# A change to a kernel

A Trainium2 kernel in raw Bass. Each change is traced through the code before it is run; then its result is given, and at the end why.

## The inputs

From the reference program:

~~~python
kernel_name = 'mk_seq_preln_d4_jaxref_r8_fb8ea1'
~~~

The reference program's inputs, by name, type and shape:

~~~text
L0_attn_x: float32 [4, 1024, 128]
L0_attn_W_Q: float32 [128, 128]
L0_attn_W_K: float32 [128, 128]
L0_attn_W_V: float32 [128, 128]
L0_attn_W_O: float32 [128, 128]
L0_ffn_w_gate: float32 [128, 8]
L0_ffn_w_expert: float32 [128, 128]
L0_ffn_b_expert: float32 [128]
L1_attn_qkv_w: float32 [3072, 128]
L1_attn_z_w: float32 [1024, 128]
L1_attn_b_w: float32 [8, 128]
L1_attn_a_w: float32 [8, 128]
L1_attn_conv_w: float32 [3072, 1, 4]
L1_attn_dt_bias: float32 [8]
L1_attn_A_log: float32 [8]
L1_attn_norm_w: float32 [128]
L1_attn_out_w: float32 [128, 1024]
L1_ffn_Wqkv: float32 [6, 128, 3072]
L1_ffn_q_scale: float32 [6, 64]
L1_ffn_k_scale: float32 [6, 64]
L1_ffn_Wo: float32 [6, 1024, 128]
L1_ffn_ln_g: float32 [6, 128]
L1_ffn_ln_b: float32 [6, 128]
L1_ffn_W1: float32 [6, 128, 682]
L1_ffn_b1: float32 [6, 682]
L1_ffn_W2: float32 [6, 341, 128]
L1_ffn_b2: float32 [6, 128]
L2_ffn_gate_w: float32 [8, 128]
L2_ffn_w1: float32 [8, 256, 128]
L2_ffn_w2: float32 [8, 128, 256]
L2_ffn_w3: float32 [8, 256, 128]
L3_attn_Wq: float32 [128, 128]
L3_attn_Wk: float32 [128, 128]
L3_attn_Wv: float32 [128, 128]
L3_attn_Wb: float32 [128, 4]
L3_attn_conv_q_w: float32 [128, 4]
L3_attn_conv_k_w: float32 [128, 4]
L3_attn_conv_v_w: float32 [128, 4]
L3_attn_local_w: float32 [128, 7]
L3_attn_mid_w: float32 [128, 25]
L3_attn_r_w1: float32 [184, 368]
L3_attn_r_b1: float32 [368]
L3_attn_r_w2: float32 [368, 16]
L3_attn_r_b2: float32 [16]
L3_attn_mix_w: float32 [4, 32]
L3_attn_onorm_w: float32 [32]
L3_attn_Wo: float32 [128, 128]
L3_ffn_router_w: float32 [8, 128]
L3_ffn_router_b: float32 [8]
L3_ffn_expert_w: float32 [8, 128, 128]
L3_ffn_expert_b: float32 [8, 128]
~~~

## The kernel

This version passes the check below. Parts that the changes do not touch are left out, as marked.

~~~python
from contextlib import ExitStack
import numpy as np
import concourse.bass as bass
from concourse import mybir
F32 = mybir.dt.float32
U32 = mybir.dt.uint32
ACT = mybir.ActivationFunctionType
ALU = mybir.AluOpType
AX = mybir.AxisListType
ds = bass.ds
P = 128
BATCH = 4
BLOCKS = 8
TILES = BATCH * BLOCKS
SEQ = BLOCKS * P
G = 4
# ... lines 17 to 26 left out
    def sb(self, name, shape, dt=F32):
        return self.ctx.enter_context(self.nc.sbuf_tensor(f"{self.name}_{name}", shape, dt))
# ... lines 29 to 49 left out
        self.engine, self.sem, self.n = engine, sem, 0
# ... lines 51 to 56 left out
def flat(ap):
    return ap.rearrange("p a d -> p (a d)")
# ... lines 59 to 62 left out
        s = st.sems("loaded")
# ... lines 64 to 71 left out
def layernorm_stage(nc, X, XN, XNT, c):
    NGROUPS = TILES // LN_GROUP
    with Stage(nc, f"ln{nc.next_id()}") as st:
# ... lines 75 to 78 left out
        s = st.sems("stats_done aggr_done var_ready std_ready rstd_done xn_ready turned_ready xnt_done")
        with nc.Block(no_gpsimd_drain=True) as block:
            @block.vector
            def _(v):
# ... lines 83 to 93 left out
                def normalize(g):
                    r = slice(g * LN_GROUP, (g + 1) * LN_GROUP)
                    v.wait_ge(s["std_ready"], g + 1)
# ... lines 97 to 110 left out
            def _(a):
                for g in range(NGROUPS):
                    r = slice(g * LN_GROUP, (g + 1) * LN_GROUP)
                    a.wait_ge(s["var_ready"], g + 1)
                    a.activation(std[:, r], var[:, r], ACT.Sqrt).then_inc(s["std_ready"], 1)
                for n in range(TILES // G):
                    a.wait_ge(s["turned_ready"], n + 1)
                    a.activation(XNT[:, n * G * P:(n + 1) * G * P], turned[:, n % 4, :],
                                 ACT.Copy).then_inc(s["xnt_done"], 1)
# ... lines 120 to 159 left out
HG = 4
# ... lines 161 to 266 left out
def causal_heads(nc, st, X, XNT, c, WT, WOT, Qtok, Ktok, Vaug, pv):
# ... lines 268 to 272 left out
    part = st.sb("part", [P, 2, 4, HG])
# ... lines 274 to 288 left out
    with nc.Block(no_gpsimd_drain=True) as block:
# ... lines 290 to 429 left out
        def _(a):
            def split(b, n):
                key = ("qkv", b, n)
                a.wait_ge(s["slot_full"], plan.slot[key] + 1)
                for w, tok in enumerate((Qtok[:, b % 2], Ktok, Vaug[:, b % 2])):
                    last = a.activation(tok[:, 2 * n, :, 0:HD0],
                                        slot_of(key)[:, 0, w * P:(w + 1) * P].rearrange("p (h d) -> p h d", d=HD0),
                                        ACT.Copy)
                last.then_inc(s["slot_a"], 1)
            def keep(key, to):
                a.wait_ge(s["slot_full"], plan.slot[key] + 1)
                a.activation(to, slot_of(key).rearrange("p k n -> p (k n)"), ACT.Copy).then_inc(s["slot_a"], 1)
# ... lines 442 to 454 left out
            def take_sums(n, k):
                a.wait_ge(s["weighed"], n * ROUNDS0 + CHUNK_END[k] + 1)
                a.activation(sums[:, k, :], pv[:], ACT.Copy).then_inc(s["sums_out"], 1)
            def keep_ring(key, to):
                a.wait_ge(s["ring_full"], plan.ring[key] + 1)
                a.activation(to, ring_of(key), ACT.Copy).then_inc(s["ring_a"], 1)
# ... lines 461 to 500 left out
        def _(v):
            count = {"masked": 0, "rsum": 0}
            def split(b, n):
                key = ("qkv", b, n)
                v.wait_ge(s["slot_full"], plan.slot[key] + 1)
                for w, tok in enumerate((Qtok[:, b % 2], Ktok, Vaug[:, b % 2])):
# ... lines 507 to 509 left out
            def row_max(n, r, half):
# ... lines 511 to 523 left out
                for t, k, w, at in pieces:
                    to = Qtok[:, n // NGRP % 2, t, hs, MAX_ROW] if t < 4 else part[:, k, t - 4, 2 * half:2 * half + 2]
                    last = v.tensor_reduce(to, o[:, :, at:at + w], AX.X, ALU.max, negate=True)
                last.then_inc(s["slot_v"], 1)
            def join_max(n):
                v.wait_ge(s["slot_v"], plan.slot_read_v(("score", n, ROUNDS0 - 1, 1)))
                v.tensor_tensor(Qtok[:, n // NGRP % 2, 4:8, heads_of(n % NGRP, 0, HG), MAX_ROW], part[:, 0], part[:, 1],
# ... lines 531 to 570 left out
def l0_ffn_stage(nc, X, XNT, c, w_gate, w_expert, b_expert):
    with Stage(nc, "f0") as outer:
# ... lines 573 to 577 left out
            s = st.sems("loaded")
# ... lines 579 to 589 left out
        with Stage(nc, "f0s") as st:
            xs = st.sb("xs", [P, G * P])
# ... lines 592 to 603 left out
            s = st.sems("xs_ready logits_ready y_ready chosen shifted exps place_ready added chain")
            with nc.Fori(0, TILES // G) as i:
                with nc.Block(no_gpsimd_drain=True) as block:
                    @block.scalar
                    def _(a):
                        a.activation(xs[:], XNT[:, ds(i * G * P, G * P)], ACT.Copy).then_inc(s["xs_ready"], 1)
# ... lines 610 to 612 left out
                    def _(pe):
                        pe.wait_ge(s["xs_ready"], 1)
                        for j in range(G):
                            last = pe.matmul(logits[:, j, :], xs[:, j * P:(j + 1) * P], wg[:], start=True, stop=True)
                        last.then_inc(s["logits_ready"], 1)
                        for j in range(G):
                            pe.matmul(y[:, j, :], xs[:, j * P:(j + 1) * P], we[:], start=True, stop=False)
                            last = pe.matmul(y[:, j, :], c.ones[0:1, :], bias[:], start=False, stop=True)
                        last.then_inc(s["y_ready"], 1)
# ... lines 622 to 629 left out
                    def _(v):
                        step = Chain(v, s["chain"])
# ... lines 632 to 655 left out
                        v.wait_ge(s["y_ready"], 1)
# ... lines 657 to 660 left out
                        last.then_inc(s["added"], 1)
                        v.wait_ge(s["added"], 1)
                st.end_step()
HEADS1 = 8
TAPS = 4
RMS_EPS = 1e-6
LEVELS = [1, 2, 4, 8, 16, 32, 64]
def l1_gates_stage(nc, XNT, c, a_b_wT, dt_row, alog_row, g_all, beta_all):
    H = HEADS1
    with Stage(nc, "g1") as outer:
# ... lines 671 to 688 left out
        with Stage(nc, "g1s") as st:
            xs = st.sb("xs", [P, G * P])
# ... lines 691 to 693 left out
            s = st.sems("xs_ready a_ready b_ready th_ready mag_ready soft_ready done chain act_chain")
            with nc.Fori(0, TILES // G) as i:
                with nc.Block(no_gpsimd_drain=True) as block:
                    @block.scalar
                    def _(a):
                        a.activation(xs[:], XNT[:, ds(i * G * P, G * P)], ACT.Copy).then_inc(s["xs_ready"], 1)
                        step = Chain(a, s["act_chain"])
                        a.wait_ge(s["b_ready"], 1)
                        a.activation(th[:], pb[:], ACT.Tanh, scale=0.5).then_inc(s["th_ready"], 1)
                        a.wait_ge(s["mag_ready"], 1)
                        step(a.activation(mag[:], mag[:], ACT.Exp, scale=-1.0))
                        a.activation(mag[:], mag[:], ACT.Ln, bias=1.0).then_inc(s["soft_ready"], 1)
                    @block.tensor
                    def _(pe):
                        pe.wait_ge(s["xs_ready"], 1)
                        for j in range(G):
                            last = pe.matmul(pb[:, j, :], xs[:, j * P:(j + 1) * P], a_b_wT[:, H:2 * H], start=True, stop=True)
                        last.then_inc(s["b_ready"], 1)
                        for j in range(G):
                            pe.matmul(pa[:, j, :], xs[:, j * P:(j + 1) * P], a_b_wT[:, 0:H], start=True, stop=False)
# ... lines 714 to 716 left out
                    def _(v):
                        step = Chain(v, s["chain"])
# ... lines 719 to 730 left out
def l1_attention_stage(nc, X, XNT, c, d):
    H = HEADS1
    xnt4 = XNT[:].rearrange("p (b s) -> p b s", b=BATCH)
    with Stage(nc, "a1") as outer:
# ... lines 735 to 741 left out
        with Stage(nc, "a1c") as st:
            s = st.sems("loaded done")
            with nc.Block(no_gpsimd_drain=True) as block:
# ... lines 745 to 752 left out
                def _(v):
                    v.wait_ge(s["loaded"], 64)
                    v.tensor_scalar(half_norm[:, 1:2], half_norm[:, 0:1], 0.5, None, ALU.mult).then_inc(s["done"], 1)
# ... lines 756 to 766 stand in the diff
        xs = outer.sb("xs", [P, 2, G, P + TAPS - 1])
        eps = outer.sb("eps", [P, 1])
        with Stage(nc, "a1z") as st:
            s = st.sems("zeroed")
            with nc.Block(no_gpsimd_drain=True) as block:
                @block.vector
                def _(v):
# ... lines 774 to 776 left out
                    v.memset(hist[:, :, :, 0:TAPS - 1], 0.0)
# ... lines 778 to 781 left out
        with Stage(nc, "a1s") as st:
            delta_chunk_steps(nc, st, X, xnt4, c, d, w, raw_w, taps, half_norm, S, hist, g_all, beta_all, nb_all, XT, T64, xs,
                              eps, small)
SMALL = 5
BLOCK_PAIRS = ((0, 1), (2, 3))
def quarter(n):
    return slice(32 * n, 32 * n + 32)
# ... lines 789 to 795 stand in the diff
    ktok, vtok, AT, gatez = (st.sb(n, [P, 2, G, P]) for n in ("ktok", "vtok", "AT", "gatez"))
    N, Nc, lev = st.sb("N", four), st.sb("Nc", tiny), st.sb("lev", [P, SMALL, G, 32])
    T, XTc, Zt, Zt6 = st.sb("T", tiny), st.sb("XTc", tiny), st.sb("Zt", tiny), st.sb("Zt6", [P, G, 64])
    R, kS, u, uend = (st.sb(n, four) for n in ("R", "kS", "u", "uend"))
    o, osq, y, yT, newS = (st.sb(n, four) for n in ("o", "osq", "y", "yT", "newS"))
    bank = [st.ps(f"bank{n}", (P, G, P)) for n in range(8)]
    s = st.sems("xs_ready raw_ps raw_copied conv_ready hist_kept ga_ready sums_ps decays_ready dt_ps E_ready sb_ready "
# ... lines 803 to 811 stand in the diff
    def of_chunk(x, t):
        return x[:].rearrange("p (b t) h -> p b t h", b=G)[:, :, t % BLOCKS, t // BLOCKS]
    def weights(t):
        return w[:, t // BLOCKS % 2]
# ... lines 816 to 820 left out
    with nc.Block(no_gpsimd_drain=True) as block:
        @block.sync
        def _(sp):
            for n in range(HEADS1):
# ... lines 825 to 831 stand in the diff
                    sp.dma_start(taps[:, n % 2, k, :], d["L1_attn_conv_w"][at:at + P, :, :].rearrange("p a t -> p (a t)")
                                 ).then_inc(s["loaded"], 16)
                sp.dma_start(raw_w[:, 3, :], d["L1_attn_z_w"][n * P:(n + 1) * P, :]).then_inc(s["loaded"], 16)
                sp.dma_start(raw_w[:, 4, :], d["L1_attn_out_w"][:, n * P:(n + 1) * P]).then_inc(s["loaded"], 16)
        @block.tensor
        def _(pe):
            def turn_weights(n, part):
                if n is None:
                    return
                if part == 0:
                    pe.wait_ge(s["loaded"], 8 * 16 * (n + 1))
                    if n >= 1:
# ... lines 844 to 853 stand in the diff
                for b in range(G):
                    last = pe.matmul(out[:, b, :], lhs(b), rhs(b), start=True, stop=True)
                last.then_inc(sem, 1)
            def turn_four(out, src, sem):
                for b in range(G):
                    last = pe.transpose(out[:, b, :], src[:, b, :], c.ident)
                last.then_inc(sem, 1)
# ... lines 861 to 868 left out
            for step in range(steps):
# ... lines 870 to 897 left out
                def tx(n):
# ... lines 899 to 902 left out
                    if n < SMALL:
# ... lines 904 to 907 left out
                        if n == 1 and step % BLOCKS in (6, 7) and step // BLOCKS + 1 < HEADS1:
                            pe.wait_ge(s["w_ready"], 2 * (step // BLOCKS + 1) + step % BLOCKS - 5)
                        if n == 1 and e is not None:
                            pe.wait_ge(s["added"], e + 1)
# ... lines 912 to 924 left out
                    else:
                        pe.wait_ge(s["x5_ready"], q + 1)
                        for b in range(G):
# ... lines 928 to 951 stand in the diff
                        pe.wait_ge(s["s_used"], r)
                    pe.wait_ge(s["gatez_ready"], r + 1)
                    four_of(bank[5], lambda b: conv[:, r % 3, K, b, :], lambda b: S[:, b, :], s["kS_ps"])
                if e is not None:
                    pe.wait_ge(s["y_ready"], e + 1)
                    pe.wait_ge(s["E_ready"], min(step, CHUNKS))
# ... lines 958 to 969 stand in the diff
                    pe.wait_ge(s["xs_ready"], j + 1)
                    pe.wait_ge(s["w_ready"], 2 * (j // BLOCKS) + 2)
                    if q is not None:
                        pe.wait_ge(s["N_ready"], q + 1)
                    pe.matmul(flat(bank[0][:]), weights(j)[:, K_W, :], xs[:, j % 2, :, T0:], start=True,
                              stop=True).then_inc(s["raw_ps"], 1)
                if e is not None:
                    pe.wait_ge(s["yT_ready"], e + 1)
                    if q is not None or r is not None:
                        pe.wait_ge(s["x6_ready"], r + 1)
                    four_of(bank[4], lambda b: yT[:, b, :], lambda b: weights(e)[:, OUT_W, :], s["out_ps"])
                if r is not None:
                    pe.wait_ge(s["R_ready"], r + 1)
                    pe.wait_ge(s["x6_ready"], r + 1)
                    if r >= 1:
                        pe.wait_ge(s["yT_ready"], r)
# ... lines 986 to 988 left out
                if j is not None:
                    if q is not None:
                        pe.wait_ge(s["ktok_ready"], q + 1)
                    pe.matmul(flat(bank[3][:]), weights(j)[:, Q_W, :], xs[:, j % 2, :, T0:], start=True,
                              stop=True).then_inc(s["raw_ps"], 1)
                tx(1)
                if r is not None:
# ... lines 996 to 1001 stand in the diff
                    pe.wait_ge(s["qS_used"], r + 1)
                if r is not None and r % BLOCKS < BLOCKS - 1:
                    four_of(bank[6], lambda b: ktok[:, r % 2, b, :], lambda b: uend[:, b, :], s["s_ps"])
                tx(2)
                if j is not None:
                    pe.wait_ge(s["ga_ready"], j + 1)
                    if j >= 1:
# ... lines 1009 to 1026 stand in the diff
                        pe.wait_ge(s["o_done"], r + 1)
                    four_of(bank[5], lambda b: xs[:, q % 2, b, T0:], lambda b: weights(q)[:, Z_W, :], s["z_ps"])
                zt(6)
                if j is not None:
                    if r is not None:
                        pe.wait_ge(s["s_used"], r + 1)
                    if j >= 1:
                        pe.wait_ge(s["decays_ready"], j)
                    for n, m in enumerate((c.upto, c.after, c.ones)):
# ... lines 1036 to 1043 left out
        def _(a):
            def keep_weights(n, part):
                if n is None:
                    return
# ... lines 1048 to 1059 stand in the diff
                        a.wait_ge(s["out_ps"], BLOCKS * (n - 1))
# ... lines 1061 to 1067 stand in the diff
                j, q, r, e = phases(step)
                def evict_z(n):
                    if q is None:
# ... lines 1071 to 1074 left out
                    if n < 6:
                        a.activation(Zt[:], bank[1][:, :, 0:32], ACT.Copy).then_inc(s["zt_ready"], 1)
                    else:
                        a.activation(Zt6[64:P], bank[1][64:P, :, 0:64], ACT.Copy).then_inc(s["zt_ready"], 1)
# ... lines 1079 to 1085 stand in the diff
                if q is not None:
                    a.wait_ge(s["N_ready"], q + 1)
                    if q >= 1:
                        a.wait_ge(s["lev_ready"], q)
                    for n in range(4):
                        last = a.activation(Nc[quarter(n)], N[quarter(n), :, quarter(n)], ACT.Copy)
                    last.then_inc(s["Nc_ready"], 1)
                if e is not None:
                    a.wait_ge(s["yT_ps"], e + 1)
                    if e >= 1:
                        a.wait_ge(s["out_ps"], e)
                    a.activation(yT[:], bank[7][:], ACT.Copy).then_inc(s["yT_ready"], 1)
                if q is not None:
                    a.wait_ge(s["ktok_ps"], q + 1)
                    a.activation(ktok[:, q % 2], bank[3][:], ACT.Copy).then_inc(s["ktok_ready"], 1)
                keep_raw(0, 0)
# ... lines 1102 to 1107 stand in the diff
                        last = a.activation(osq[:, b, :], o[:, b, :], ACT.Square, accum_out=msq[:, b:b + 1])
                    last.then_inc(s["msq_ready"], 1)
                evict_z(3)
                if r is not None:
                    a.wait_ge(s["msq_ready"], r + 1)
                    a.activation(std[:], msq[:], ACT.Sqrt, scale=1.0 / P, bias=eps[:]).then_inc(s["std_ready"], 1)
# ... lines 1114 to 1120 left out
                if q is not None:
                    a.wait_ge(s["vtok_ps"], q + 1)
                    a.activation(vtok[:, q % 2], bank[3][:], ACT.Copy).then_inc(s["vtok_ready"], 1)
                if q is not None:
# ... lines 1125 to 1127 left out
                    a.activation(T64[quarter(0), :, 0:32], T[quarter(0)], ACT.Copy)
                    a.activation(T64[quarter(1), :, 32:64], T[quarter(1)], ACT.Copy).then_inc(s["T64a_ready"], 1)
                evict_z(5)
                if q is not None:
                    a.wait_ge(s["t_ps"], LT * q + 5)
                    a.activation(T64[quarter(1), :, 0:32], bank[2][quarter(1), :, 0:32], ACT.Copy).then_inc(s["T64b_ready"], 1)
                    a.wait_ge(s["z_ps"], q + 1)
                    a.activation(gatez[:, q % 2], bank[5][:], ACT.Tanh, scale=0.5).then_inc(s["tanh_ready"], 1)
# ... lines 1136 to 1143 left out
        def _(g):
            for step in range(steps):
                j, q, r, e = phases(step)
# ... lines 1147 to 1153 stand in the diff
                        g.tensor_copy(xs[:, j % 2, :, T0:], xnt4[:, :, 0:P]).then_inc(s["xs_ready"], 1)
                    else:
                        g.tensor_copy(xs[:, j % 2], xnt4[:, :, at - T0:at + P]).then_inc(s["xs_ready"], 1)
                if r is not None:
                    if r >= 1:
                        g.wait_ge(s["s_used"], r)
                    g.wait_ge(s["decays_ready"], r + 1)
                    g.tensor_tensor(newS[:], S[:], spread(decays[:, r % 3, 2, :], P), ALU.mult).then_inc(s["newS_ready"], 1)
# ... lines 1162 to 1175 left out
                if j is not None:
# ... lines 1177 to 1179 left out
                        g.wait_ge(s["N_ready"], j)
                    g.tensor_tensor(Estrict[:], E[:], sb[:], ALU.mult).then_inc(s["strict_ready"], 1)
                    if j >= 1:
# ... lines 1183 to 1189 stand in the diff
                            g.memset(hist[:, :, :, 0:T0], 0.0).then_inc(s["hist_kept"], 1)
        @block.vector
        def _(v):
            chain = Chain(v, s["chain"])
            ident = small[:, SMALL:SMALL + 1, :].broadcast_to(tiny)
            for step in range(steps):
# ... lines 1196 to 1198 left out
                    beta = spread(of_chunk(beta_all, r), P)
                    decay = [spread(decays[:, r % 3, n, :], P) for n in range(2)]
                def convolve(n, first, end):
# ... lines 1202 to 1210 stand in the diff
                                                      in1=into, op0=ALU.mult, op1=ALU.add)
                        if i < T0 - 1:
                            chain(last)
                        else:
                            last.then_inc(s["conv_ready"], 1)
# ... lines 1216 to 1234 left out
                if r is not None:
                    v.wait_ge(s["kS_ps"], r + 1)
                    chain(v.tensor_tensor(kS[:], bank[5][:], decay[0], ALU.mult))
# ... lines 1238 to 1252 left out
                if e is not None:
                    v.wait_ge(s["out_ps"], e + 1)
                    mine = X[:].rearrange("p (b t) d -> p b t d", b=G)[:, :, e % BLOCKS, :]
                    v.tensor_tensor(mine, bank[4][:], mine, ALU.add).then_inc(s["added"], 1)
                if r is not None:
# ... lines 1258 to 1262 left out
                    if r >= 1:
                        v.wait_ge(s["msq_ready"], r)
                    v.tensor_tensor(o[:], bank[6][:], decay[0], ALU.mult).then_inc(s["qS_used"], 1)
                grow(1)
                convolve(0, 0, 1)
                if r is not None:
# ... lines 1269 to 1271 left out
                    if r % BLOCKS < BLOCKS - 1:
                        v.wait_ge(s["s_ps"], r + 1 - r // BLOCKS)
                        v.wait_ge(s["newS_ready"], r + 1)
                        v.tensor_tensor(S[:], bank[6][:], newS[:], ALU.add).then_inc(s["s_used"], 1)
                    else:
                        v.wait_ge(s["newS_ready"], r + 1)
                        v.memset(S[:], 0.0).then_inc(s["s_used"], 1)
                grow(2)
                convolve(0, 1, T0)
# ... lines 1281 to 1284 left out
                convolve(1, 0, 2)
                grow(4)
                convolve(1, 2, T0)
                if q is not None:
                    v.wait_ge(s["x_ps"], LX * q + 5)
                    for lo, hi in BLOCK_PAIRS:
                        last = v.tensor_copy(XT[quarter(lo), slot, :, quarter(hi)], bank[4][quarter(lo), :, 0:32])
                    last.then_inc(s["x5_ready"], 1)
# ... lines 1293 to 1304 stand in the diff
                    v.tensor_tensor(y[:], y[:], spread(rstd[:], P), ALU.mult).then_inc(s["y_ready"], 1)
            v.wait_ge(s["added"], CHUNKS)
    st.end_step()
DEPTH = 6
HEADSW = 16
HDW = 64
INNER = HEADSW * HDW
# ... lines 1312 to 1320 left out
def l1_ffn_stage(nc, X, padded, XNT, c, d):
    Y = padded[:, 1:TILES + 1, :]
    with Stage(nc, "w") as outer:
        rope = outer.sb("rope", [P, 4, BLOCKS + 1, HDW])
        scaled = outer.sb("scaled", [P, 4, BLOCKS + 1, HDW])
# ... lines 1326 to 1336 left out
            s = st.sems("loaded")
# ... lines 1338 to 1346 left out
        with nc.Fori(0, DEPTH) as l:
            with Stage(nc, "wl") as st:
# ... lines 1349 to 1351 left out
                with nc.Block(no_gpsimd_drain=True) as block:
                    @block.sync
                    def _(sp):
# ... lines 1355 to 1367 left out
                        for n, (k0, k1) in enumerate(PIECES):
# ... lines 1369 to 1377 left out
                    def _(pe):
                        pe.wait_ge(s["rows_loaded"], 32)
                        pe.matmul(flat(pr[:]), c.ones[0:1, :], qk_rows[:].rearrange("a n d -> a (n d)"), start=True,
                                  stop=True).then_inc(s["rows_ps"], 1)
                    @block.vector
                    def _(v):
# ... lines 1384 to 1386 left out
                        for n in range(2):
                            v.tensor_tensor(scaled[:, 2 * n], rope[:, 2 * n],
                                            qks[:, n:n + 1, :].broadcast_to([P, BLOCKS + 1, HDW]), ALU.mult)
                            for k in range(2):
                                o, p = k * 32, 32 - k * 32
                                v.tensor_tensor(scaled[:, 2 * n + 1, :, o:o + 32], rope[:, 2 * n + 1, :, o:o + 32],
                                                qks[:, n:n + 1, p:p + 32].broadcast_to([P, BLOCKS + 1, 32]), ALU.mult)
                st.end_step()
            with Stage(nc, "wa") as st:
                window_attention_steps(nc, st, padded, XNT, c, scaled, band, has_prev, shifts, wqkv, wo)
            with Stage(nc, "wf") as st:
                geglu_steps(nc, st, Y, c, shifts, w1, w2, b1, gb)
        with Stage(nc, "wx") as st:
            s = st.sems("added")
            with nc.Block(no_gpsimd_drain=True) as block:
                @block.vector
                def _(v):
                    v.tensor_tensor(X[:], X[:], Y, ALU.add).then_inc(s["added"], 1)
                    v.wait_ge(s["added"], 1)
            st.end_step()
def window_attention_steps(nc, st, Y, XNT, c, scaled, band, has_prev, shifts, wqkv, wo):
# ... lines 1408 to 1415 left out
    rot, part = (XNT[:, n * 2 * INNER:(n + 1) * 2 * INNER].rearrange("p (n h d) -> p n h d", n=2, d=HDW)
# ... lines 1417 to 1431 left out
    s = st.sems("y_copied xsT_ps xsT_ready q_ps k_ps v_ps v_ready v_moved sq_q sq_k k_norm_in q_norm_in k_root q_root k_rnorm q_rnorm "
                "q_part k_part q_sum q_rot k_sum k_rot qT_ps kT_ps qT_ready kT_ready kT_kept scores_ps "
                "sc_ready max_ready less_max probs_ready total_in total_ready pT_ps pT_ready o_ps o_ready "
                "oT_ps oT_ready out_ps added zeroed")
    Q, K = 0, 1
    bank = {Q: 0, K: 2}
# ... lines 1438 to 1441 left out
    def pipeline_step(block, k, u, last_step, turn_in=None, project=None, score=None, attend=None):
# ... lines 1443 to 1459 left out
        def _(g):
# ... lines 1461 to 1472 left out
            if project is not None:
                for n, (part_in, summed, rnorm_in, done) in enumerate((("k_part", "k_sum", "k_rnorm", "k_rot"),
# ... lines 1475 to 1477 left out
                    g.tensor_tensor(rot[:, at], rot[:, at], part[:, at], ALU.add).then_inc(s[summed], 1)
# ... lines 1479 to 1492 left out
        def _(a):
# ... lines 1494 to 1500 left out
            if attend is not None:
# ... lines 1502 to 1505 left out
                a.activation(flat(pc[:]), flat(sc[:]), ACT.Exp, scale=QK_SCALE).then_inc(s["probs_ready"], 1)
# ... lines 1507 to 1512 left out
            if attend is not None:
# ... lines 1514 to 1516 left out
                a.activation(flat(pT[:]), two_banks(back, 0), ACT.Copy).then_inc(s["pT_ready"], 1)
            if turn_in is not None:
# ... lines 1519 to 1521 left out
                a.activation(xsT[:, u, :], back[:, 1, 0:P], ACT.Copy).then_inc(s["xsT_ready"], 1)
            if project is not None:
# ... lines 1524 to 1526 left out
                a.activation(v_all[:, w, :], two_banks(front, bank[K]), ACT.Copy).then_inc(s["v_ready"], 1)
# ... lines 1528 to 1530 left out
                a.activation(kT[:, w, :, WINDOW:KEYS],
                             front[:, bank[K]:bank[K] + 2, :].rearrange("p k (h n) -> p (k h) n", n=P),
                             ACT.Copy).then_inc(s["kT_ready"], 1)
            if attend is not None:
                a.wait_ge(s["oT_ps"], k + 1)
                a.activation(flat(oT[:]), two_banks(back, 0), ACT.Copy).then_inc(s["oT_ready"], 1)
# ... lines 1537 to 1540 left out
            if project is not None:
                a.wait_ge(s["qT_ps"], k + 1)
                a.activation(qT[:, w], front[:, bank[Q]:bank[Q] + 2, :].rearrange("p k (h n) -> p (k h) n", n=P),
                             ACT.Copy).then_inc(s["qT_ready"], 1)
        @block.tensor
        def _(pe):
# ... lines 1547 to 1560 left out
            if attend is not None:
                pe.wait_ge(s["probs_ready"], k + 1)
                if k >= 1:
                    pe.wait_ge(s["added"], k)
# ... lines 1565 to 1629 left out
            if attend is not None:
# ... lines 1631 to 1633 left out
                last.then_inc(s["out_ps"], 1)
        @block.vector
        def _(v):
# ... lines 1637 to 1661 left out
            def add_out(n, count):
                mine = Y[:, ds(n + 1, 1), :].rearrange("p a d -> p (a d)")
                v.wait_ge(s["out_ps"], count)
                v.tensor_tensor(mine, back[:, 0, 0:P], mine, ALU.add).then_inc(s["added"], 1)
# ... lines 1666 to 1697 left out
            if attend is not None and k == last_step:
                add_out(attend, k + 1)
                v.wait_ge(s["added"], k + 1)
    with nc.Block(no_gpsimd_drain=True) as block:
# ... lines 1702 to 1707 left out
        def _(v):
# ... lines 1709 to 1713 left out
            v.memset(Y[:, TILES + 1:TILES + 3, :], 0.0).then_inc(s["added"], 1)
            v.wait_ge(s["added"], 1)
# ... lines 1716 to 1734 left out
def geglu_steps(nc, st, Y, c, shifts, w1, w2, b1, gb):
# ... lines 1736 to 1745 left out
    s = st.sems("ones_set shifted stats_done aggr_done var_ready std_ready rstd_done xn_ready xn_ps xnT_ready a_ps g_ps "
                "gate_ready hid_ready out_ps added")
    with nc.Block(no_gpsimd_drain=True) as block:
# ... lines 1749 to 1755 left out
        def _(a):
            def root(i):
                a.wait_ge(s["var_ready"], i + 1)
                a.activation(std[:], var[:], ACT.Sqrt).then_inc(s["std_ready"], 1)
# ... lines 1760 to 1780 left out
        def _(pe):
# ... lines 1782 to 1810 left out
            def narrow(i, js):
                pe.wait_ge(s["hid_ready"], 3 * i + 3)
                if i >= 2:
                    pe.wait_ge(s["added"], i - 1)
# ... lines 1815 to 1819 left out
                if js[-1] == G - 1:
                    last.then_inc(s["out_ps"], 1)
# ... lines 1822 to 1840 left out
        def _(v):
# ... lines 1842 to 1852 left out
            def normalize(i):
                v.wait_ge(s["std_ready"], i + 1)
# ... lines 1855 to 1862 left out
            def multiply(i, n):
# ... lines 1864 to 1867 left out
                if i >= 2:
                    v.wait_ge(s["out_ps"], i - 1)
# ... lines 1870 to 1874 left out
            def accumulate(i):
                v.wait_ge(s["out_ps"], i + 1)
                v.tensor_tensor(Y[:, tiles_of(i), :], outp[:, i % 2], Y[:, tiles_of(i), :], ALU.add).then_inc(s["added"], 1)
# ... lines 1878 to 1890 left out
            v.wait_ge(s["added"], GROUPS)
    st.end_step()
COS_EPS = 1e-8
def l2_attention_stage(nc, X, XN, XNT, c):
    with Stage(nc, "a2") as st:
        xs = st.sb("xs", [P, SEQ])
# ... lines 1897 to 1901 left out
        scale = st.sb("scale", [P, 2, SEQ])
# ... lines 1903 to 1909 left out
        with nc.Fori(0, BATCH) as b:
            with nc.Block(no_gpsimd_drain=True) as block:
                @block.scalar
                def _(a):
                    a.activation(xs[:], XNT[:, ds(b * SEQ, SEQ)], ACT.Copy).then_inc(s["xs_ready"], 1)
# ... lines 1915 to 1917 left out
                    a.activation(rrow[:], wide[:, 0, :], ACT.Copy).then_inc(s["rrow_done"], 1)
# ... lines 1919 to 1926 left out
                def _(v):
# ... lines 1928 to 1946 left out
                    for t in range(BLOCKS):
# ... lines 1948 to 1953 left out
                        v.tensor_tensor(tile(X, b * BLOCKS + t), mean[:, t % 2, :], tile(X, b * BLOCKS + t),
                                        ALU.add).then_inc(s["added"], 1)
                    v.wait_ge(s["added"], BLOCKS)
# ... lines 1957 to 1983 left out
def l2_ffn_stage(nc, X, XNT, c, gate_w, w1, w2, w3):
    with Stage(nc, "f2") as outer:
# ... lines 1986 to 1996 left out
        with Stage(nc, "f2s") as st:
            xs = st.sb("xs", [P, G * P])
# ... lines 1999 to 2014 left out
            s = st.sems("xs_ready logits_ready shifted1 exps h1_ready h3_ready th_ready act_ready y_ready y_used "
                        "added chain")
            with nc.Fori(0, TILES // G) as i:
                with nc.Block(no_gpsimd_drain=True) as block:
                    @block.scalar
                    def _(a):
                        a.activation(xs[:], XNT[:, ds(i * G * P, G * P)], ACT.Copy).then_inc(s["xs_ready"], 1)
# ... lines 2022 to 2024 left out
                        for n in range(2 * EXPERTS):
# ... lines 2026 to 2028 left out
                            a.activation(th[:, n % 2, :], h1[:, n % 2, :], ACT.Tanh, scale=0.5).then_inc(s["th_ready"], 1)
                    @block.tensor
                    def _(pe):
# ... lines 2032 to 2035 left out
                        def second_product(e):
# ... lines 2037 to 2043 left out
                            last.then_inc(s["y_ready"], 1)
# ... lines 2045 to 2057 left out
                    def _(v):
# ... lines 2059 to 2096 left out
                        def hidden(n):
# ... lines 2098 to 2101 left out
                            if n >= 4:
                                v.wait_ge(s["y_ready"], (n - 4) // 2 + 1)
# ... lines 2104 to 2106 left out
                        def gather(e):
                            v.wait_ge(s["y_ready"], e + 1)
# ... lines 2109 to 2123 left out
                        v.tensor_tensor(X[:, ds(i * G, G), :], acc[:], X[:, ds(i * G, G), :], ALU.add).then_inc(s["added"], 1)
                        v.wait_ge(s["added"], 1)
# ... lines 2126 to 2142 left out
def l3_paths_stage(nc, outer, XNT, c, d, outs):
    proj = outer.sb("proj", [P, 3, P])
    wb = outer.sb("wb", [P, HEADS3])
    taps = outer.sb("taps", [P, 3, TAPS])
# ... lines 2147 to 2154 left out
    S = outer.sb("S", [P, P])
    with Stage(nc, "a3w") as st:
        s = st.sems("loaded")
# ... lines 2158 to 2174 left out
    with nc.Fori(0, BATCH) as b:
        with Stage(nc, "a3p") as st:
            rawp = st.ps("rawp", (P, 3, SEQ))
            s = st.sems("raw_ready raw_copied conv_ready th_ready silu_ready done chain")
            with nc.Block(no_gpsimd_drain=True) as block:
# ... lines 2180 to 2187 left out
                def _(a):
                    for n in range(3):
                        a.wait_ge(s["raw_ready"], n + 1)
                        a.activation(raw[:, n, TAPS - 1:], rawp[:, n, :], ACT.Copy).then_inc(s["raw_copied"], 1)
                    for n in range(3):
                        a.wait_ge(s["conv_ready"], n + 1)
# ... lines 2194 to 2197 left out
                def _(v):
                    step = Chain(v, s["chain"])
                    v.memset(S[:], 0.0)
                    def convolve(out, src, w, taps_n):
                        step(v.tensor_scalar(out, src[:, taps_n - 1:taps_n - 1 + SEQ], w[:, taps_n - 1:taps_n], None, ALU.mult))
                        for k in range(taps_n - 1):
                            last = v.scalar_tensor_tensor(out=out, in0=src[:, k:k + SEQ], scalar=w[:, k:k + 1], in1=out,
                                                          op0=ALU.mult, op1=ALU.add)
                            if k < taps_n - 2:
                                step(last)
                        return last
                    for n in range(3):
                        v.wait_ge(s["raw_copied"], n + 1)
# ... lines 2211 to 2222 left out
def l3_chunk_steps(nc, st, XNT, c, b, wb, masks, qk, vh, lm, S, outs):
# ... lines 2224 to 2226 left out
    xs, q, k0, kn, kn_tok, q2, k2, R, u = (st.sb(n, [P, P]) for n in
# ... lines 2228 to 2366 left out
def l3_router_stage(nc, outer, X, XNT, c, d, outs):
# ... lines 2368 to 2406 left out
    with Stage(nc, "a3s") as st:
        NP = len(PAIRS)
        xs = st.sb("xs", [P, G, P])
# ... lines 2410 to 2558 left out
                    v.tensor_tensor(X[:, ds(i * G, G), :], outp[:], X[:, ds(i * G, G), :], ALU.add).then_inc(s["added"], 1)
                    v.wait_ge(s["added"], 1)
            st.end_step()
def l3_ffn_stage(nc, X, XNT, c, router_w, router_b, expert_w, expert_b):
    with Stage(nc, "f3") as outer:
# ... lines 2564 to 2569 left out
            s = st.sems("loaded")
# ... lines 2571 to 2577 left out
        with Stage(nc, "f3s") as st:
            xs = st.sb("xs", [P, G * P])
# ... lines 2580 to 2644 left out
def build(nc, d, out, stages):
    with ExitStack() as ctx:
        def sb(name, shape):
            return ctx.enter_context(nc.sbuf_tensor(name, shape, F32))
# ... lines 2649 to 2652 left out
        for k, stage in enumerate(SUBLAYERS):
            if k in stages:
                with ExitStack() as inner:
                    padded = inner.enter_context(nc.sbuf_tensor(f"XN{k}", [P, TILES + 3, P], F32))
                    XN = padded[:, 1:TILES + 1, :]
                    XNT = inner.enter_context(nc.sbuf_tensor(f"XNT{k}", [P, TILES * P], F32))
# ... lines 2659 to 2686 left out
def more_constants():
# ... lines 2688 to 2696 left out
    scale = ((half + 0.4 * HDW) / (1.4 * HDW)).astype(np.float64)[None, :] ** power[:, None]
# ... lines 2698 to 2749 left out
~~~

## The check

Each version is built for the chip and then run in the instruction-level simulator with its race detector on. The run must end, and the outputs must be finite and agree with the reference within bounds. A version can fail by a data race, a semaphore race, a deadlock, NaN or inf, wrong values, a read of memory that it has not written, or a refusal by the build. The simulator fills memory that was never written with NaN and refuses most reads of bytes that still belong to an earlier tile.

## Change 1, to the kernel above

~~~diff
--- before.py
+++ after.py
@@ -756,11 +756,11 @@
                     v.wait_ge(s["done"], 1)
             st.end_step()
         l1_gates_stage(nc, XNT, c, abT, rows[:, 0:H], rows[:, H:2 * H], g_all, beta_all)
-        w = outer.sb("w", [P, 2, 4 + TAPS, P])
-        raw_w = outer.sb("raw_w", [P, 4 + TAPS, P])
+        w = outer.sb("w", [P, 2, 5, P])
+        raw_w = outer.sb("raw_w", [P, 5, P])
         taps = outer.sb("taps", [P, 2, 3, TAPS])
         S = outer.sb("S", [P, G, P])
-        hist = outer.sb("hist", [P, 2, G, P + TAPS - 1])
+        hist = outer.sb("hist", [P, 3, G, P + TAPS - 1])
         nb_all = outer.sb("nb_all", [P, TILES, H])
         XT = outer.sb("XT", [P, 2, G, P])
         T64 = outer.sb("T64", [P, G, 64])
@@ -789,7 +789,7 @@
 def delta_chunk_steps(nc, st, X, xnt4, c, d, w, raw_w, taps, half_norm, S, hist, g_all, beta_all, nb_all, XT, T64, xs, eps,
                       small):
     four, tiny = [P, G, P], [P, G, 32]
-    conv = st.sb("conv", [P, 3, 2, G, P])
+    conv = st.sb("conv", [P, 3, 3, G, P])
     decays = st.sb("decays", [P, 3, 3, G])
     msq, std, rstd = (st.sb(n, [P, G]) for n in ("msq", "std", "rstd"))
     ga, E, sb, Eincl, Estrict = (st.sb(n, four) for n in ("ga", "E", "sb", "Eincl", "Estrict"))
@@ -803,9 +803,9 @@
                 "strict_ready incl_ready gram_ps N_ready Nc_ready lev0_ready lev_ready zt_ps zt_ready t_ps T_ready "
                 "T64a_ready T64b_ready x_ps X_ready x5_ready x6_ready ktok_ps ktok_ready vtok_ps vtok_ready z_ps tanh_ready "
                 "gatez_ready qk_ps AT_ready kS_ps qS_ps qS_used R_ready u_ps u_ready uend_ready o_ps o_done s_ps "
-                "loaded scaled w_ps w_ready newS_ready s_used msq_ready std_ready y_ready yT_ps yT_ready out_ps added chain")
+                "loaded w_ps w_ready newS_ready s_used msq_ready std_ready y_ready yT_ps yT_ready out_ps added chain")
     K, T0 = 0, TAPS - 1
-    QC = 1
+    QC, VC = 1, 2
     LZ, LT, LX, LD = 7, 5, 6, 5
     CHUNKS = HEADS1 * BLOCKS
     Q_W, K_W, Z_W, OUT_W, V_W = range(5)
@@ -825,7 +825,7 @@
                 if n >= 1:
                     sp.wait_ge(s["w_ps"], 2 * n)
                 if n >= 2:
-                    sp.wait_ge(s["conv_ready"], 2 * BLOCKS * (n - 1))
+                    sp.wait_ge(s["conv_ready"], 3 * BLOCKS * (n - 1))
                 for k in range(3):
                     at = (k * HEADS1 + n) * P
                     sp.dma_start(raw_w[:, k, :], d["L1_attn_qkv_w"][at:at + P, :]).then_inc(s["loaded"], 16)
@@ -844,10 +844,9 @@
                         pe.wait_ge(s["T64b_ready"], step)
                 else:
                     pe.wait_ge(s["w_ready"], 2 * n + 1)
-                    pe.wait_ge(s["scaled"], n + 1)
                     if n >= 1:
                         pe.wait_ge(s["T64b_ready"], step)
-                for k, m in enumerate((0, 1, 3, 4) if part == 0 else (2, 5, 6, 7)):
+                for k, m in enumerate((0, 1, 3, 4) if part == 0 else (2,)):
                     last = pe.transpose(bank[2][:, k, :], raw_w[:, m, :], c.ident)
                 last.then_inc(s["w_ps"], 1)
             def four_of(out, lhs, rhs, sem):
@@ -928,24 +927,12 @@
                             last = pe.matmul(bank[4][0:64, b, 0:64], Zt6[64:P, b, :], XT[64:P, v, b, 64:P], start=True,
                                              stop=True)
                         last.then_inc(s["x_ps"], 1)
-                def vtok_part(b):
-                    if q is None:
-                        return
-                    if b == 0:
-                        pe.wait_ge(s["ktok_ready"], q + 1)
-                        if j is not None:
-                            pe.wait_ge(s["raw_copied"], 2 * j + 2)
-                    for n in range(TAPS):
-                        last = pe.matmul(bank[3][:, b, :], xs[:, q % 2, b, n:n + P], weights(q)[:, V_W + n, :], start=(n == 0),
-                                         stop=(n == TAPS - 1))
-                    if b == G - 1:
-                        last.then_inc(s["vtok_ps"], 1)
                 if q is not None:
                     kq = conv[:, q % 3, K]
-                    pe.wait_ge(s["conv_ready"], 2 * q + 1)
+                    pe.wait_ge(s["conv_ready"], 3 * q + 1)
                     if q >= 1:
                         pe.wait_ge(s["AT_ready"], q)
-                    pe.wait_ge(s["raw_copied"], 2 * q + 1)
+                    pe.wait_ge(s["raw_copied"], 3 * q + 1)
                     four_of(bank[0], lambda b: kq[:, b, :], lambda b: kq[:, b, :], s["gram_ps"])
                 if r is not None:
                     if r >= 1:
@@ -958,12 +945,12 @@
                     turn_four(bank[7], y, s["yT_ps"])
                 if r is not None:
                     pe.wait_ge(s["decays_ready"], min(step, CHUNKS))
-                    pe.wait_ge(s["conv_ready"], 2 * r + 2)
+                    pe.wait_ge(s["conv_ready"], 3 * r + 2)
                     four_of(bank[6], lambda b: conv[:, r % 3, QC, b, :], lambda b: S[:, b, :], s["qS_ps"])
                 if q is not None:
                     if q >= 1:
                         pe.wait_ge(s["vtok_ready"], q)
-                    pe.wait_ge(s["raw_copied"], 2 * q + 2)
+                    pe.wait_ge(s["raw_copied"], 3 * q + 2)
                     turn_four(bank[3], conv[:, q % 3, K], s["ktok_ps"])
                 zt(0)
                 if j is not None:
@@ -996,6 +983,10 @@
                     pe.wait_ge(s["u_ready"], r + 1)
                     pe.wait_ge(s["AT_ready"], r + 1)
                     four_of(bank[5], lambda b: AT[:, r % 2, b, :], lambda b: u[:, b, :], s["o_ps"])
+                if j is not None:
+                    pe.wait_ge(s["raw_copied"], 3 * j + 1)
+                    pe.matmul(flat(bank[0][:]), weights(j)[:, V_W, :], xs[:, j % 2, :, T0:], start=True,
+                              stop=True).then_inc(s["raw_ps"], 1)
                 zt(2)
                 if r is not None:
                     pe.wait_ge(s["uend_ready"], r + 1)
@@ -1009,18 +1000,20 @@
                         pe.wait_ge(s["E_ready"], j)
                     four_of(bank[7], lambda b: ga[:, b, :], lambda b: c.upto, s["dt_ps"])
                 zt(3)
-                vtok_part(0)
                 tx(3)
-                vtok_part(1)
                 zt(4)
-                vtok_part(2)
                 tx(4)
-                vtok_part(3)
+                if q is not None:
+                    pe.wait_ge(s["ktok_ready"], q + 1)
+                    if j is not None:
+                        pe.wait_ge(s["raw_copied"], 3 * j + 2)
+                    pe.wait_ge(s["conv_ready"], 3 * q + 3)
+                    turn_four(bank[3], conv[:, q % 3, VC], s["vtok_ps"])
                 zt(5)
                 if q is not None:
-                    pe.wait_ge(s["conv_ready"], 2 * q + 2)
+                    pe.wait_ge(s["conv_ready"], 3 * q + 2)
                     if j is not None:
-                        pe.wait_ge(s["raw_copied"], 2 * j + 1)
+                        pe.wait_ge(s["raw_copied"], 3 * j + 3)
                     four_of(bank[0], lambda b: conv[:, q % 3, K, b, :], lambda b: conv[:, q % 3, QC, b, :], s["qk_ps"])
                     tx(5)
                     if r is not None:
@@ -1048,12 +1041,6 @@
                 into = w[:, n % 2]
                 if part == 0:
                     a.wait_ge(s["loaded"], 8 * 16 * (n + 1))
-                    if n >= 1:
-                        a.wait_ge(s["w_ps"], 2 * n)
-                    for i in reversed(range(TAPS)):
-                        last = a.activation(raw_w[:, 2 if i == 0 else 4 + i, :], raw_w[:, 2, :], ACT.Copy,
-                                            scale=taps[:, n % 2, 2, i:i + 1])
-                    last.then_inc(s["scaled"], 1)
                 a.wait_ge(s["w_ps"], 2 * n + 1 + part)
                 if part == 0:
                     if n >= 2:
@@ -1061,7 +1048,7 @@
                     a.activation(into[:, 0:3, :], bank[2][:, 0:3, :], ACT.Copy)
                     a.activation(into[:, OUT_W, :], bank[2][:, 3, :], ACT.Copy, scale=half_norm[:, 1:2]).then_inc(s["w_ready"], 1)
                 else:
-                    a.activation(into[:, V_W:V_W + TAPS, :], bank[2][:], ACT.Copy).then_inc(s["w_ready"], 1)
+                    a.activation(into[:, V_W, :], bank[2][:, 0, :], ACT.Copy).then_inc(s["w_ready"], 1)
             keep_weights(0, 0)
             keep_weights(0, 1)
             for step in range(steps):
@@ -1079,7 +1066,7 @@
                 def keep_raw(n, at):
                     if j is None:
                         return
-                    a.wait_ge(s["raw_ps"], 2 * j + n + 1)
+                    a.wait_ge(s["raw_ps"], 3 * j + n + 1)
                     if j >= 1:
                         a.wait_ge(s["hist_kept"], j)
                     a.activation(hist[:, n, :, T0:], bank[at][:], ACT.Copy).then_inc(s["raw_copied"], 1)
@@ -1102,6 +1089,7 @@
                 evict_z(1)
                 keep_raw(1, 3)
                 evict_z(2)
+                keep_raw(2, 0)
                 if r is not None:
                     a.wait_ge(s["o_done"], r + 1)
                     for b in range(G):
@@ -1147,7 +1135,6 @@
                 if j is not None:
                     if j >= 2:
                         g.wait_ge(s["z_ps"], j - 1)
-                        g.wait_ge(s["vtok_ps"], j - 1)
                     at = j % BLOCKS * P
                     if at == 0:
                         g.memset(xs[:, j % 2, :, 0:T0], 0.0)
@@ -1183,7 +1170,7 @@
                         g.wait_ge(s["AT_ready"], j)
                     g.tensor_tensor(Eincl[:], E[:], c.upto.unsqueeze(1).broadcast_to(four), ALU.mult).then_inc(s["incl_ready"], 1)
                     if j < CHUNKS - 1:
-                        g.wait_ge(s["conv_ready"], 2 * j + 2)
+                        g.wait_ge(s["conv_ready"], 3 * j + 3)
                         if j % BLOCKS < BLOCKS - 1:
                             g.tensor_copy(hist[:, :, :, 0:T0], hist[:, :, :, P:P + T0]).then_inc(s["hist_kept"], 1)
                         else:
@@ -1202,9 +1189,9 @@
                     if j is None:
                         return
                     into = conv[:, j % 3, n]
-                    t = taps[:, j // BLOCKS % 2, 1 - n]
+                    t = taps[:, j // BLOCKS % 2, (1, 0, 2)[n]]
                     if first == 0:
-                        v.wait_ge(s["raw_copied"], 2 * j + n + 1)
+                        v.wait_ge(s["raw_copied"], 3 * j + n + 1)
                         chain(v.tensor_scalar(into, hist[:, n, :, T0:], t[:, T0:TAPS], None, ALU.mult))
                     for i in range(first, end):
                         last = v.scalar_tensor_tensor(out=into, in0=hist[:, n, :, i:i + P], scalar=t[:, i:i + 1],
@@ -1293,12 +1280,14 @@
                     v.wait_ge(s["qk_ps"], q + 1)
                     v.wait_ge(s["incl_ready"], q + 1)
                     v.tensor_tensor(AT[:, slot], bank[0][:], Eincl[:], ALU.mult).then_inc(s["AT_ready"], 1)
+                convolve(2, 0, 2)
                 if q is not None:
                     v.wait_ge(s["tanh_ready"], q + 1)
                     v.scalar_tensor_tensor(out=gatez[:, slot], in0=gatez[:, slot], scalar=1.0, in1=bank[5][:],
                                            op0=ALU.add, op1=ALU.mult).then_inc(s["gatez_ready"], 1)
                     v.wait_ge(s["x_ps"], LX * q + 6)
                     v.tensor_copy(XT[0:64, slot, :, 64:P], bank[4][0:64, :, 0:64]).then_inc(s["x6_ready"], 1)
+                convolve(2, 2, T0)
                 if r is not None:
                     v.wait_ge(s["std_ready"], r + 1)
                     chain(v.reciprocal(rstd[:], std[:]))
~~~

### Trace

1. The hunks, in order.
 - `w`, `raw_w`: 8 slots become 5. `hist`: 2 planes become 3.
 - `conv`: `[P, 3, 2, G, P]` becomes `[P, 3, 3, G, P]`.
 - Semaphore `scaled` is dropped; `VC = 2` is added.
 - Sync queue: the `conv_ready` count goes from 2 to 3 per chunk.
 - `turn_weights`: the `scaled` wait goes; part 1 transposes only matrix 2 into `bank[2][:, 0]`.
 - `vtok_part` is removed. The gram waits become `conv_ready 3q+1` and `raw_copied 3q+1`.
 - The qS and ktok counts are rescaled.
 - New V product into bank 0, after `o_ps`.
 - `vtok` becomes a transpose of `conv[..., VC]` into bank 3; qk waits `conv_ready 3q+2` and `raw_copied 3j+3`.
 - Scalar: the tap scaling is removed; part 1 keeps one matrix; `keep_raw` counts by 3; `keep_raw(2, 0)` is added.
 - GpSimd: the `vtok_ps` wait goes; history keeping waits `3j+3`.
 - Vector: tap index `(1, 0, 2)[n]`; `convolve(2, ...)` is added in two parts.

2. Sizes per partition: `w` shrinks by 3072 bytes, `raw_w` by 1536; `hist` grows by 4*131*4 = 2096 and `conv` by 3*4*128*4 = 6144. The net growth is 3632 bytes. The total cannot be formed from the printed lines, and the growth is small.

3. Weights. Is any slot past 4 still used? Transposes use 0, 1, 3, 4 and then 2; the kept slots are 0:3, `OUT_W` = 3 and `V_W` = 4. `w[:, :, 2]` is Z from `raw_w` 3, the fourth transpose is output from `raw_w` 4, and V comes from `raw_w` 2. All fit in five. Loads per head are 3 qkv, 3 taps, z and out, so eight DMAs of 16, matching `8 * 16 * (n + 1)`. The scalar engine no longer writes `raw_w`, and Sync reloads it only after `w_ps` reaches 2n, which is both transposes of head n-1. This closes.

4. Taps. Head n reuses slot n%2 of head n-2. At n = 2 the wait is `conv_ready` >= 24, which is eight chunks of three convolutions, all of head 0. The old product order was Q-section taps for n=1 and K-section taps for n=0, through `1 - n`; `(1, 0, 2)` keeps that and gives V section 2. This closes.

5. Increment order. Vector finishes `convolve(0)`, `convolve(1)`, `convolve(2)` once per j, so K is 3j+1, Q is 3j+2 and V is 3j+3. PE raises `raw_ps` for K, Q, V, and scalar copies with `keep_raw(0, 0)`, `keep_raw(1, 3)`, `keep_raw(2, 0)` in the same order. For j=0 the values are 1, 2, 3; for j=9 they are 28, 29, 30; for j=63 they are 190, 191, 192. The counts agree.

6. Can V overwrite K's raw product in bank 0? The V product waits `raw_copied >= 3j+1`, the copy of K out of bank 0. K itself waited `N_ready q+1`, so the gram was consumed. This closes.

7. Who protects V's raw product in bank 0 afterwards? The next writer in the same step is qk, guarded by `raw_copied >= 3*j + 3`. That guard sits under `if q is not None`. At step 0, by the use of `min(step, CHUNKS)` and the phase distances, j = 0 while q, r and e are None. qk is absent, so PE leaves step 0 having issued V's product without that wait.

8. Step 1 has q = 0. PE reaches
 `pe.wait_ge(s["conv_ready"], 3 * q + 1)` = 1, no `AT_ready` wait since q < 1, then
 `pe.wait_ge(s["raw_copied"], 3 * q + 1)` = 1, and then `four_of(bank[0], ... s["gram_ps"])`.
 Bank 0 holds the raw V of chunk 0, and its reader is `a.activation(hist[:, 2, :, T0:], bank[0][:], ...)`, which raises `raw_copied` to 3. Neither wait needs 3: `raw_copied` 1 is K's copy, and `conv_ready` 1 is Vector's K convolution, which waits only `raw_copied >= 1`.

9. Does another wait order that read before the gram? After V's product in step 0, the printed PE waits are `ga_ready >= 1`, and no `E_ready` or `decays_ready` wait since j < 1. `ktok`'s wait of `3q+2` follows the gram and is also short of 3. The lines producing `ga` and those at the start of the PE step are left out; no printed line there ties them to scalar's third copy. Scalar's own `keep_raw(2, 0)` needs `raw_ps >= 3`, so it starts only after V's product finishes. Vector's K convolution can finish in parallel with it.

10. Is the gap present later? For q = 1 at step 2, step 1 had j = 1 and qk waited `raw_copied >= 6`, all of chunk 1. From step 1 onward the guard in qk covers the next gram. Only the passage from step 0 to step 1 is open. The old count `2q+1` was enough because bank 0 then took only K's raw product.

11. Consequence: TensorE writes bank 0 on all partitions while ScalarE may read it, or before it reads. The Trainium skill's PSUM page states that two engines on one bank and quadrant at once is a collision, not arbitrated by the chip, so a semaphore must separate them. None does. If the simulated timing happens to separate the two, the race detector still has an unordered read and write.

12. Bank 3: raw Q waits `ktok_ready`; the vtok transpose waits `ktok_ready q+1` and `raw_copied 3j+2`. The next step's ktok waits `vtok_ready q`. At step 1, `3q+2` = 2 covers raw Q of chunk 0. This closes.

13. `conv` V slot: the transpose of chunk q waits `conv_ready 3q+3`, and slot j%3 is rewritten three steps later. Vector's x6 wait at the earlier step follows PE's vtok in program order, since the last `x_ps` comes after it. Closed.

14. `xs`: is dropping the `vtok_ps` wait safe? The remaining readers are the raw products and Z; PE matmuls complete in order and `z_ps >= j-1` covers chunk j-2, after its raw products. Closed.

15. Third history plane: `hist[:, :, :, 0:TAPS - 1]` zeroes all planes, and the GpSimd carry waits `conv_ready 3j+3` before shifting them. Scalar waits `hist_kept`. Closed.

16. Deadlock: V's product needs only K's copy; scalar's third copy precedes its `o_done` wait, and `o_ps` is issued before V's product. Vector places `convolve(2)` after `AT_ready`, whose qk waits only scalar's copy. No cycle is seen.

17. Weighing: one fault stands, the gram of chunk 0 into bank 0 against scalar's read of chunk 0's raw V, unordered on every schedule by the printed lines. Wrong values could follow from it, but the detector should meet the race first. The remaining doubt is an ordering wait in omitted lines. The forecast is a data race.

Verdict before the run: it fails with a data race (chance of passing: 12 in 100).

### Result

The version failed with a data race.

~~~text
PsumBankConflict: PSUM bank conflict (core 0): PE WRITE(a1s_bank0) and the earlier Activation READ(a1s_bank0) both use PSUM bank 0, partitions 0-31, and nothing orders them: the earlier instruction is Activation instruction #883 and engine PE is only synchronized with Activation instructions through #881.
Prior Instruction I-32976 : ACT Activation wait:S[a1s_raw_ps]>=3 out=[dt.float32@a1_hist_set+1051:[[1572, 128], [131, 4], [1, 128]]] in=[dt.float32@a1s_bank0_set:[[512, 128], [1, 512]], 0, 1, 0] func=ActivationFunctionType.Copy  update:S[a1s_raw_copied]++1
Current Instruction I-10169 :  PE Matmult wait:S[a1s_raw_copied]>=1 out=[dt.float32@a1s_bank0_set:[[512, 128], [1, 128]]] in=[dt.float32@a1s_conv_set:[[4608, 128], [1, 128]], dt.float32@a1s_conv_set:[[4608, 128], [1, 128]]] start_tensor_calc=True stop_tensor_calc=True tile_size=(128, 128) tile_position=(0, 0) 
~~~

## Trying a fix

Step 8 found it: instruction #883, waiting for `raw_ps` >= 3, is `keep_raw(2, 0)` reading `bank[0]`; the TensorE matmul, waiting for `raw_copied` >= 1, is chunk 0's gram. TensorE is synchronized only through #881. The gram must wait for the third copy, `3 * q + 3`.

~~~diff
--- before.py
+++ after.py
@@ -933,5 +933,5 @@
                     if q >= 1:
                         pe.wait_ge(s["AT_ready"], q)
-                    pe.wait_ge(s["raw_copied"], 3 * q + 1)
+                    pe.wait_ge(s["raw_copied"], 3 * q + 3)
                     four_of(bank[0], lambda b: kq[:, b, :], lambda b: kq[:, b, :], s["gram_ps"])
                 if r is not None:
~~~

ScalarE alone raises `raw_copied` for these three copies, so `3 * q + 3` orders the gram after the last read of bank 0 for chunk q. That copy belongs to the preceding step, and the V product it needs is already issued, so no cycle appears. From step 1 on, the wait before `qk_ps` already required the same count. The remaining doubt is a second fault in the V path or in left-out lines that the early stop hid. Chance of passing: 88 in 100.

The patched version passed the check.

The run confirms that waiting for chunk q's third copy removes the race, and that no second fault was hidden behind it; the patched version was not run on a chip. The patch cures the fault and gives up no part of the change. The overlap in bank 0 that it removes, chunk 0's gram against the V copy, is the fault itself. The awaited copy is the last read of a raw product of chunk q out of bank 0, not the last read of that bank for chunk q: the gram and the qk product of chunk q are read there later. By the printed lines, the gram's `conv_ready` wait, raised to `3 * q + 3`, would also order it, since `convolve(2, 0, 2)` waits for that copy; that version was not run.

## Why change 1 failed

The rule comes from the message and the Trainium skill's PSUM page: two engines on one bank and quadrant at once collide, and the chip does not arbitrate. A chip could be harmed: a collision, or a gram overwriting V before it is copied. Before the change, `2 * q + 1` covered ScalarE's sole copy of a raw product out of bank 0.

The trace in hindsight. The forecast was right. Steps 7 to 9 decided it.

Step 16 is false where it says "whose qk waits only scalar's copy". The qk product also waits `conv_ready` for `3 * q + 2`, which Vector raises for chunk q a step earlier, so no cycle follows.

Step 7 rested on phase distances that are not printed, and step 9 left open whether an omitted line orders the pair. The message settles the second, and the patched version's pass shows that no further wait was needed. Step 2's buffer shapes also fit the message's strides, 1572 for `hist` and 4608 for `conv`.

To carry over. When a change adds an access to a PSUM bank, check that every access by another engine to the same bank and quadrant is ordered before or after it, by a direct wait or through other waits. Check the first pipeline step too, where a conditional block that holds the guard may be skipped.
